# A change to a kernel

A Trainium2 kernel in raw Bass. Each change is traced through the code before it is run; then its result is given, and at the end why.

## The inputs

From the reference program:

~~~python
kernel_name = 'mk_vit_tower_cls_d1_tok_img256_r4_2c8682'
~~~

The reference program's inputs, by name, type and shape:

~~~text
x: float32 [16, 64, 56, 56]
cls_tok: float32 [1, 1, 64]
L0_tok_W1: float32 [576, 64]
L0_tok_b1: float32 [64]
L0_tok_W2: float32 [64, 576]
L0_tok_b2: float32 [576]
L0_tok_W3: float32 [576, 64]
L0_tok_b3: float32 [64]
L0_attn_A_diag: float32 [64]
L0_attn_B: float32 [64, 64, 2]
L0_attn_C: float32 [64, 64, 2]
L0_attn_D: float32 [64]
L0_attn_dt: float32 [64]
L0_ffn_W_gat: float32 [64, 16]
L0_ffn_att_src: float32 [4, 4]
L0_ffn_att_dst: float32 [4, 4]
L0_ffn_b_gat: float32 [16]
L0_ffn_ln_gamma: float32 [16]
L0_ffn_ln_beta: float32 [16]
L0_ffn_W1: float32 [4, 64, 128]
L0_ffn_b1: float32 [4, 128]
L0_ffn_W2: float32 [4, 128, 64]
L0_ffn_b2: float32 [4, 64]
L0_ffn_edge_index: int32 [2, 262144]
~~~

## The kernel

This version passes the check below. Parts that the changes do not touch are left out, as marked.

~~~python
import concourse.bass as bass
from concourse import mybir
from contextlib import ExitStack
f32 = mybir.dt.float32
i32 = mybir.dt.int32
bf16 = mybir.dt.bfloat16
ALU = mybir.AluOpType
ACT = mybir.ActivationFunctionType
AX = mybir.AxisListType
IMAGES, CH, SIDE = 16, 64, 56
TOKENS = SIDE * SIDE
SEQ = TOKENS + 1
NODES = IMAGES * SEQ
ROWS = 8
CHUNK = ROWS * SIDE
CHUNKS = TOKENS // CHUNK
STEPS = CHUNK + 1
PAD = SIDE + 2
TAPS = 9
FOLD = 4
FP = CHUNK // FOLD
HEADS, EXPERTS = 4, 4
HE = HEADS * EXPERTS
HIDDEN = 128
TW = HE + 2 * HEADS
VW = HEADS + HE
RW = 2 * HEADS + HE
GRAPH_NODES = 16 * 1024
EDGES = 262144
P = 128
COLS = EDGES // P
HALF = COLS // 2
KEY_BASE = 0x30000000
NODE_SHIFT = 14
NODE_MASK = (1 << NODE_SHIFT) - 1
SAMPLE = 32
SAMPLES = COLS // SAMPLE
GRAPH_IMAGES = -(-GRAPH_NODES // SEQ)
EPS = 1e-5
DENOM_EPS = 1e-16
BIG = 1.0e30
TAP_PAIRS = 4
TILES = 2 * TAP_PAIRS + 1
LAST_TILE = TILES - 1
SLOTS = 3
SLOT_ROWS = ROWS + 2
def run(image, first=0, last=CHUNKS):
    return [(image, c) for c in range(first, last)]
LANES = [run(0) + run(1) + run(2, 2) +
# ... lines 50 to 52 left out
NSTEP = len(LANES[0])
GRAPH_STEPS = 19
EMPTY = 4
TURNS = list(range(GRAPH_STEPS)) + [None] * EMPTY + list(range(GRAPH_STEPS, NSTEP)) + [None] * 4
assert len(LANES[1]) == NSTEP and sorted(LANES[0] + LANES[1]) == [(n, c) for n in range(IMAGES) for c in range(CHUNKS)]
def stored_after(j):
    nodes = set(range(0, NODES, SEQ))
    for lane in LANES:
        for image, c in lane[:j + 1]:
            n0 = image * SEQ + 1 + c * CHUNK
            nodes.update(range(n0, n0 + CHUNK))
    return {k for k in range(GRAPH_NODES // P) if nodes.issuperset(range(k * P, (k + 1) * P))}
TILES_AFTER = [sorted(stored_after(j) - (stored_after(j - 1) if j else set())) for j in range(GRAPH_STEPS)]
assert sum(len(t) for t in TILES_AFTER) == P
def spans(tiles):
    out = []
    for k in tiles:
        if out and out[-1][1] == k:
            out[-1][1] = k + 1
        else:
            out.append([k, k + 1])
    return out
SC = 128
SIZES = [SC] * (COLS // SC - 1) + [112, 16]
SCHUNKS = len(SIZES)
FROM = [sum(SIZES[:k]) for k in range(SCHUNKS)]
assert sum(SIZES) == COLS
def gathered(k):
    return 16 * sum(SIZES[k % 2:k + 1:2])
NO_EDGES = EDGES + P
NT = 512
FF = NT // P
PAIR = 2 * NT
OUT_PAIRS = -(-(NODES - GRAPH_NODES) // PAIR)
GRAPH_PAIRS = GRAPH_NODES // PAIR
PAIRS = OUT_PAIRS + GRAPH_PAIRS
GK = 89
GATE_BATCHES = [GRAPH_NODES, GRAPH_NODES + P * GK, NODES - P * GK]
NODE_BATCHES = [(0, 24), (24, 56), (56, 88), (88, 112), (112, 128)]
NB = 32
BACK = 8
AHEAD = 3
SORT_AT = 4
SEARCH_AT = 12
BUSY_FROM = 4
BUSY_COLS = 256
BUSY = 22
BUSY_ROWS = 4
BETWEEN = [lambda p: 0, lambda p: 11, lambda p: 3 * p, lambda p: 3 * p]
FIRST_SEARCHED = 112
STARTS_AT = 26
ENDS_AT = 22
RAW_AT = 26
PSUM_FROM = GRAPH_STEPS + 4
EARLY_STEPS = 17
SCAN_AFTER_TURN = {31: 0, 37: 1, 43: 2, 49: 3, 54: 4, 59: 5, 63: 6}
SCAN_AFTER_PAIR = {4: 7, 14: 8, 24: 9, 35: 10, 44: 11}
GROUP = 4
def turn_source(phase, back):
    src = 0
    for n in range(phase):
        src = 1 - src ^ n % 2
    return 1 - src ^ phase % 2 if back else src
SORTED_IN = 1 - turn_source(6, 1)
def wait(eng, sem, value):
    if value > 0:
        eng.wait_ge(sem, value)
def build(nc, x, cls_tok, tokW1, tokb1, tokW2, tokb2, tokW3, tokb3, A_diag, Bmat, Cmat, Dvec, dtv,
          W_gat, att_src, att_dst, b_gat, ln_gamma, ln_beta, W1, b1, W2, b2, edges, out):
    keys_d = nc.dram_tensor("keys_d", [P * SAMPLES, SAMPLE], f32, kind="Internal").ap()
    starts_d = nc.dram_tensor("starts_d", [GRAPH_NODES + 1, 1], i32, kind="Internal").ap()
    adst_d = nc.dram_tensor("adst_d", [EDGES + P, HEADS], f32, kind="Internal").ap()
    table = nc.dram_tensor("table", [NODES, TW], f32, kind="Internal").ap()
    h_tok = nc.dram_tensor("h_tok", [NODES, CH], f32, kind="Internal").ap()
    xnT = nc.dram_tensor("xnT", [CH, NODES], f32, kind="Internal").ap()
    partial = nc.dram_tensor("partial", [NO_EDGES + 1, RW], f32, kind="Internal").ap()
    outputs_d = nc.dram_tensor("outputs_d", [2 * GRAPH_PAIRS * P, FF * EXPERTS * CH], f32, kind="Internal").ap()
    gates = nc.dram_tensor("gates", [NODES, EXPERTS], f32, kind="Internal").ap()
    ctx = ExitStack()
    with ctx:
        def sb(name, shape, dt=f32):
            return ctx.enter_context(nc.sbuf_tensor(name, shape, dt))
        def sem(name):
            return ctx.enter_context(nc.semaphore(name))
# ... lines 137 to 178 left out
        HW = HEADS * SC
# ... lines 180 to 207 left out
        SB = SAMPLES // 4
# ... lines 209 to 213 left out
        ARENA = 28056
        arena = sb("arena", [P, ARENA])
        at = [0]
        def carve(shape, dt=f32, pool=arena, limit=ARENA):
            n = 1
            for d in shape:
# ... lines 220 to 231 left out
        def early(shape, dt=f32):
            return carve(shape, dt, early_words, HE * SC)
# ... lines 234 to 295 left out
        GATED = len(gated_y)
        ps = ctx.enter_context(nc.psum_tensor("ps", [P, 8 * NT]))
        def bank(n, k=1):
            return ps[:, n * NT:(n + k) * NT]
# ... lines 300 to 312 left out
        S = {n: sem(n) for n in names}
# ... lines 314 to 316 left out
        raws = [S["raw0"], S["raw1"]]
        gath = [[S["gath00"], S["gath01"]], [S["gath10"], S["gath11"]]]
        search = [S["search0"], S["search1"]]
        scattered = [S["scattered0"], S["scattered1"]]
        res_st = [S["res_st0"], S["res_st1"]]
# ... lines 322 to 324 left out
        yst = [S["yst0"], S["yst1"]]
        nrows = [[S["nrow00"], S["nrow01"]], [S["nrow10"], S["nrow11"]]]
        yin = [S[f"yin{n}"] for n in range(BACK)]
        WEIGHT_LOADS = 44
        FRONT_OVER = 4
        HALVES = 2 * OUT_PAIRS
# ... lines 331 to 333 left out
        off = bass.IndirectOffsetOnAxis
        def node_count(n, half, upto):
            return 16 * sum(j // GROUP % 2 == half for a, b in NODE_BATCHES[n % 2:n + 1:2] for j in range(a, min(b, upto)))
        def x_loads(s):
            return 10 + sum(2 for z in range(2) if LANES[z][s][1] in (0, CHUNKS - 1))
        def x_count(s):
            return 16 * sum(x_loads(t) for t in range(s % SLOTS, s + 1, SLOTS))
        def own_count(j):
            return 16 * sum(len(spans(TILES_AFTER[t])) for t in range(j % 2, j + 1, 2))
        def stage(turn, lag):
            return TURNS[turn - lag] if turn >= lag else None
        def begun(turn):
            return sum(s is not None for s in TURNS[:max(turn, 0)])
        def node_of(j, z):
            image, c = LANES[z][j]
            return image * SEQ + 1 + c * CHUNK
        def lower_upper(z):
            return slice(z * CH, (z + 1) * CH)
        def r3(ap):
            return ap.rearrange("p (r q) -> p r q", q=SIDE)
        def slot(tile, s):
            return tile[:, s % SLOTS, :].rearrange("p (r q) -> p r q", q=PAD)
        def tap_view(s, t):
            z, i = t % 2, t // 2
            if t == LAST_TILE:
                return r3(xc[:, s % SLOTS, :])
            if i == TAP_PAIRS - 1:
                return r3(xd[z][:, s % SLOTS, :])
            return slot(xa[z], s)[:, i:i + ROWS, 0:SIDE]
        def gate_of(s, t):
            return bank(1 + t % 3)[:, 0:CHUNK] if s >= PSUM_FROM else gate[t % 3]
        def pair_node(k):
            return (GRAPH_NODES + k * PAIR if k < OUT_PAIRS - 1 else
                    NODES - PAIR if k == OUT_PAIRS - 1 else (k - OUT_PAIRS) * PAIR)
        block = ctx.enter_context(nc.Block())
        @block.sync
        def _(sp):
# ... lines 371 to 374 left out
            def w(dst, src):
                n[0] += 1
                sp.dma_start(dst, src, allow_slow_non_contiguous=True).then_inc(S["weights_in"], 16)
# ... lines 378 to 408 left out
            def load_rows(s):
                for z in range(2):
# ... lines 411 to 414 left out
                    src = x[image, :, r0:r1, :]
                    va, done, h = slot(xa[z], s), xin[s % SLOTS], lower_upper(z)
                    vd, vc = r3(xd[z][:, s % SLOTS, :]), r3(xc[:, s % SLOTS, :])
                    top, bottom = int(c == 0), int(c == CHUNKS - 1)
                    right = slice(1, SIDE)
                    d(va[0:CH, rows, 1:1 + SIDE], src).then_inc(done, 16)
                    d(va[CH:P, rows, 0:SIDE], src).then_inc(done, 16)
                    d(vd[0:CH, top:ROWS, 0:SIDE - 1], x[image, :, r0:ROWS * c + ROWS - 1, right]).then_inc(done, 16)
                    d(vd[CH:P, :, 0:SIDE - 1], x[image, :, ROWS * c:ROWS * c + ROWS, right]).then_inc(done, 16)
                    d(vc[h, 0:ROWS - bottom, 0:SIDE - 1], x[image, :, ROWS * c + 1:r1, right]).then_inc(done, 16)
                    if top:
                        d(va[:, 0, :], zrow[:, :]).then_inc(done, 16)
                        d(vd[0:CH, 0, :], zrow[0:CH, 0:SIDE]).then_inc(done, 16)
                    if bottom:
                        d(va[:, SLOT_ROWS - 1, :], zrow[:, :]).then_inc(done, 16)
                        d(vc[h, ROWS - 1, :], zrow[h, 0:SIDE]).then_inc(done, 16)
            sp.wait_ge(S["pads_zero"], 1)
            for s in range(SLOTS):
# ... lines 433 to 441 left out
            def store_step(j):
                q = j % 2
                sp.wait_ge(S["tmH_out"], j + 1)
                sp.wait_ge(S["tmX_out"], j + 1)
                for z in range(2):
                    rows = slice(node_of(j, z), node_of(j, z) + CHUNK)
                    d(table[rows, :].rearrange("(p j) w -> p j w", j=FOLD),
                      t_out[q][0:FP, :, z * TW:(z + 1) * TW]).then_inc(tm_st[q], 16)
                    d(h_tok[rows, :].rearrange("(p j) w -> p j w", j=FOLD),
                      h_out[q][0:FP, :, lower_upper(z)]).then_inc(tm_st[q], 16)
                    d(xnT[:, rows], xn[q][lower_upper(z), :]).then_inc(tm_st[q], 16)
            def search_moves(s):
                if s == SEARCH_AT:
                    sp.wait_ge(S["starts_ready"], 1)
                    d(starts_d[0:GRAPH_NODES, :].rearrange("(p k) w -> p (k w)", p=P), found_i)\
                        .then_inc(S["starts_st"], 16)
                    d(starts_d[GRAPH_NODES:GRAPH_NODES + 1, :], ends_i[0:1, 0:1]).then_inc(S["starts_st"], 16)
                    sp.wait_ge(S["starts_st"], 32)
                    d(ends_i[:, :].rearrange("p (m j) -> p m j", j=FF), starts_d[1:GRAPH_NODES + 1, :]
                      .rearrange("(m p j) w -> p m (j w)", p=P, j=FF)).then_inc(S["ends_in"], 16)
                    d(starts_i.rearrange("p (m j) -> p m j", j=FF), starts_d[0:GRAPH_NODES, :]
                      .rearrange("(m p j) w -> p m (j w)", p=P, j=FF)).then_inc(S["ends_in"], 16)
            def load_own(j):
                q = j % 2
                sp.wait_ge(tm_st[q], 96 * (j // 2 + 1))
                if j >= 2:
                    wait(sp, own_in[q], own_count(j - 2))
                for k0, k1 in spans(TILES_AFTER[j]):
                    d(own_a[:, k0:k1, :], table[k0 * P:k1 * P, HE + HEADS:TW].rearrange("(k p) w -> p k w", p=P))\
                        .then_inc(own_in[q], 16)
            def load_raw(k):
                cols = slice(FROM[k] * HEADS, (FROM[k] + SIZES[k]) * HEADS)
                d(raw[k % 2][:, 0:SIZES[k], :].rearrange("p a b -> p (a b)"), adst_v[:, cols]).then_inc(raws[k % 2], 16)
            def scan_moves(k):
                sp.wait_ge(S["scan_used"], k + 1)
                d(partial_v[:, FROM[k] * RW:(FROM[k] + SIZES[k]) * RW],
                  ring[k % 2][:, 0:SIZES[k], :].rearrange("p a b -> p (a b)")).then_inc(res_st[k % 2], 16)
                if k + 2 < SCHUNKS:
                    load_raw(k + 2)
            sp.wait_ge(S["cls_st"], 48)
            for turn, s in enumerate(TURNS):
# ... lines 483 to 486 left out
                if j is not None:
                    store_step(j)
                if j is not None and 0 < j < GRAPH_STEPS:
                    load_own(j - 1)
                if j == GRAPH_STEPS - 1:
                    load_own(j)
                    sp.sem_inc(S["rows_ready"], 1)
                if s is not None and s + SLOTS < NSTEP:
                    sp.wait_ge(S["prod_done"], TILES * (s + 1))
                    load_rows(s + SLOTS)
                search_moves(s)
                if s == RAW_AT:
                    for done in scattered:
                        sp.wait_ge(done, 16 * P // 2)
                    load_raw(0)
                    load_raw(1)
# ... lines 503 to 520 left out
            def load_x(k):
                for z in range(2):
                    n0 = pair_node(k) + z * NT
                    d(xf[k % 2][lower_upper(z), :], xnT[:, n0:n0 + NT]).then_inc(ffx[k % 2], 16)
            def load_h(k):
                n0 = pair_node(k)
                d(hr[k % 2], h_tok[n0:n0 + PAIR, :].rearrange("(z p j) c -> p z j c", z=2, j=FF)).then_inc(ff[k % 2], 16)
                if k < OUT_PAIRS:
                    d(gf[k % 2], gates[n0:n0 + PAIR, :].rearrange("(z p j) c -> p z j c", z=2, j=FF))\
                        .then_inc(ff[k % 2], 16)
            def store_out(k):
                n0 = pair_node(k)
                if k < OUT_PAIRS:
                    sp.wait_ge(S["yo_done"], 2 * k + 2)
                else:
                    sp.wait_ge(S["halves_out"], 2 * (k - OUT_PAIRS) + 2)
                d(out[n0:n0 + PAIR, :].rearrange("(z p j) c -> p z j c", z=2, j=FF), yo[k % 2]).then_inc(ost[k % 2], 16)
# ... lines 538 to 541 left out
            for k in range(PAIRS):
# ... lines 543 to 545 left out
                if k < OUT_PAIRS:
# ... lines 547 to 549 left out
                    if k + 2 < OUT_PAIRS + 2:
                        load_h(k + 2)
                else:
                    for z in range(2):
                        hidx = 2 * (k - OUT_PAIRS) + z
# ... lines 555 to 560 left out
            def load_y(hidx):
                d(yback[hidx % BACK], outputs_d[hidx * P:(hidx + 1) * P, :]).then_inc(yin[hidx % BACK], 16)
            for hidx in range(BACK):
                load_y(hidx)
            for k in range(max(SCAN_AFTER_PAIR.values()) + 1, SCHUNKS - 1):
                scan_moves(k)
            sp.wait_ge(res_st[1 - last_ring], 16 * len(SIZES[1 - last_ring::2]))
            d(own.rearrange("p (m j) w -> p m (j w)", j=FF), table[0:GRAPH_NODES, :]
              .rearrange("(m p j) w -> p m (j w)", p=P, j=FF)).then_inc(S["rows_in"], 16)
# ... lines 570 to 584 left out
        def _(pool):
# ... lines 586 to 593 left out
            g.memset(center[:, :], 0.0)
            for t in (w1s, w2s, w3s):
                g.memset(t[:, :], 0.0)
            g.memset(wproj2[:, :], 0.0)
            g.memset(eps_c[:, :], EPS)
            g.memset(none[:, :], 0.0)
            g.iota(iota_i, pattern=[[1, P]], base=0, channel_multiplier=0)
            g.iota(node_i, pattern=[[1, P]], base=0, channel_multiplier=P)
            g.iota(part_i[:, :], pattern=[[1, 1]], base=0, channel_multiplier=1)
            g.drain()
            g.memset(none[:, 0:HEADS], -BIG)
            g.drain()
            for z in range(2):
                h = lower_upper(z)
                g.memset(mean[h, h], 1.0 / CH)
                g.memset(center[h, h], -1.0 / CH)
            g.drain()
            g.affine_select(out=ident[:, :], in_=ident[:, :], compare_op=ALU.not_equal, fill=1.0, base=0,
                            pattern=[[-1, P]], channel_multiplier=1)
            g.affine_select(out=shift, in_=shift, compare_op=ALU.not_equal, fill=1.0, base=1,
                            pattern=[[-1, P]], channel_multiplier=1)
            g.affine_select(out=below, in_=below, compare_op=ALU.not_equal, fill=1.0, base=-1,
                            pattern=[[-1, P]], channel_multiplier=1)
            g.affine_select(out=beyond, in_=beyond, compare_op=ALU.not_equal, fill=float(EDGES), base=1 - P,
                            pattern=[[1, 1]], channel_multiplier=1)
            g.affine_select(out=above, in_=above, compare_op=ALU.is_gt, fill=0.0, base=0,
                            pattern=[[1, P]], channel_multiplier=-1)
            g.drain()
            g.affine_select(out=center[:, :], in_=center[:, :], compare_op=ALU.not_equal,
                            fill=1.0 - 1.0 / CH, base=0, pattern=[[-1, P]], channel_multiplier=1)
            g.drain()
            g.nop().then_inc(S["consts"], 1)
            for t in (*xa, *xd, xc):
                g.memset(t, 0.0)
            g.memset(zrow[:, :], 0.0)
            for n in range(EXPERTS):
                g.memset(base[:, n:n + 1], float(EXPERTS - 1 - n))
            g.drain()
            g.nop().then_inc(S["pads_zero"], 1)
            def hold(done, value):
                pool.wait_ge(done, value)
                g.nop(nofuse=True)
            def group_landed(done, n):
                if n % GROUP == 0 and n >= 2 * GROUP:
                    m = n // GROUP
                    hold(done[m % 2], 16 * GROUP * (m // 2))
                return done[n // GROUP % 2]
            def node_group(n, j):
                half = j // GROUP % 2
                if j % GROUP == 0:
                    of = n if j - 2 * GROUP >= NODE_BATCHES[n][0] else n - 1
                    if of >= 0:
                        hold(nrows[of % 2][half], node_count(of, half, j - GROUP))
                return nrows[n % 2][half]
            def gather_group(k, i):
                half = i // GROUP % 2
                if i % GROUP == 0 and i >= 2 * GROUP:
                    hold(gath[k % 2][half], (gathered(k) - 16 * SIZES[k]) // 2 + 16 * (i // GROUP // 2 * GROUP))
                elif i % GROUP == 0 and k:
                    hold(gath[1 - k % 2][half], gathered(k - 1) // 2)
                return gath[k % 2][half]
            pool.wait_ge(S["keys_st"], 16)
            pool.wait_ge(S["search_ready"], 1)
            for k in range(P):
                done = group_landed(search, k)
                g.indirect_dma_start(out=blocks[:, k, :], out_offset=None, in_=keys_d[:, :],
                                     in_offset=off(ap=place[:, k:k + 1], axis=0)).then_inc(done, 16)
            pool.wait_ge(S["place_ready"], 1)
            pool.wait_ge(S["zeroed"], 32)
            def scatter(k, done):
                g.indirect_dma_start(out=adst_d, out_offset=off(ap=place[:, k:k + 1], axis=0),
                                     in_=own_a[:, k, :], in_offset=None).then_inc(done, 16)
            n = 0
            for j in range(EARLY_STEPS):
                wait(pool, own_in[j % 2], own_count(j))
                for k in TILES_AFTER[j]:
                    scatter(k, group_landed(scattered, n))
                    n += 1
            pool.wait_ge(S["rows_ready"], 1)
            g.indirect_dma_start(out=arow[:, :], out_offset=None, in_=table[0:GRAPH_NODES, :],
                                 in_offset=off(ap=idx[:, 0:1], axis=0)).then_inc(S["arow_in"], 16)
            for k in range(SCHUNKS):
                if k == 1:
                    for j in range(EARLY_STEPS, GRAPH_STEPS):
                        wait(pool, own_in[j % 2], own_count(j))
                        for tile_k in TILES_AFTER[j]:
                            scatter(tile_k, group_landed(scattered, n))
                            n += 1
                if k >= 2:
                    pool.wait_ge(res_st[k % 2], 16 * (k // 2))
                for j in range(FROM[k], FROM[k] + SIZES[k]):
                    done = gather_group(k, j - FROM[k])
                    g.indirect_dma_start(out=ring[k % 2][:, j - FROM[k], :], out_offset=None, in_=table[0:GRAPH_NODES, :],
                                         in_offset=off(ap=src_i[:, j:j + 1], axis=0)).then_inc(done, 16)
            for q in range(2):
                pool.wait_ge(res_st[q], 16 * len(SIZES[q::2]))
            g.indirect_dma_start(out=fix[:, :], out_offset=None, in_=partial[0:EDGES, :],
                                 in_offset=off(ap=idx[:, 1:2], axis=0)).then_inc(S["fix_in"], 16)
            pool.wait_ge(S["fixed_ready"], 1)
            g.indirect_dma_start(out=partial, out_offset=off(ap=idx[:, 2:3], axis=0), in_=fixed[:, :],
                                 in_offset=None).then_inc(S["fixed_st"], 16)
            pool.wait_ge(S["fixed_st"], 16)
            for n, (j0, j1) in enumerate(NODE_BATCHES):
                if n >= 2:
                    pool.wait_ge(S["node_used"], n - 1)
                for j in range(j0, j1):
                    done = node_group(n, j)
                    g.indirect_dma_start(out=nrow[n % 2][:, j - j0, :], out_offset=None, in_=partial[:, :],
                                         in_offset=off(ap=ends_i[:, j:j + 1], axis=0)).then_inc(done, 16)
        @block.tensor
        def _(pe):
# ... lines 705 to 707 left out
            N = IMAGES
# ... lines 709 to 724 left out
            def busy(b, n):
                for i in range(n):
                    mm(bank(b)[:, 0:BUSY_COLS], ident[:, :], w2[:, 0:BUSY_COLS], start=True, stop=True)
            def sort_turns():
# ... lines 729 to 735 left out
                for n in range(28):
                    phase, back, half = n // 4, n // 2 % 2, 1 - n % 2
                    busy(4 * back, BETWEEN[n % 4](phase))
                    pe.wait_ge(S["half_turned"] if back else S["sorted_part"], n // 4 * 2 + n % 2 + 1)
                    src = turn_source(phase, back)
                    for cb in range(half * 8, half * 8 + 8):
                        m = mm(bank(4 * back, 4)[:, cb * P:(cb + 1) * P], keys[src][:, cb * P:(cb + 1) * P],
                               ident[:, :], is_transpose=True)
# ... lines 744 to 746 left out
                for b in range(4):
                    pe.wait_ge(S["samples_ready"], b + 1)
                    for i in range(SB):
                        m = mm(bank(1)[:, 0:P], oh[b % 2][0][:, :, i], oh[b % 2][1][:, :, i],
                               start=b == 0 and i == 0, stop=b == 3 and i == SB - 1)
                    m.then_inc(S["samples_read"], 1)
                pe.wait_ge(S["rowbase_in"], 1)
# ... lines 754 to 759 left out
            def first_of_next_row(s):
                pe.wait_ge(S["starts_found"], 1)
                pe.wait_ge(S["hT_done"], s)
                mm(bank(4)[:, P:P + 1], below, start_f[:, 0:1], start=True, stop=True).then_inc(S["shifted"], 1)
            def turn_places():
                pe.wait_ge(S["place_f_ready"], 1)
                mm(bank(4)[:, 0:P], start_f, ident[:, :], is_transpose=True).then_inc(S["place_turned"], 1)
            def conv(s, turned):
                pe.wait_ge(xin[s % SLOTS], x_count(s))
                wait(pe, S["tmH_out"], turned)
                o = bank(0)[:, 0:CHUNK]
                for i in range(TAP_PAIRS):
                    for z in range(2):
                        mm(o[lower_upper(z), :], w1[:, i, :], tap_view(s, 2 * i + z), start=i == 0, stop=False,
                           skip_group_check=True)
                mm(o, w1s[:, :], tap_view(s, LAST_TILE), start=False, stop=True, skip_group_check=True)\
                    .then_inc(S["conv_done"], 1)
            def gate_pair(s, i):
                if i == 0:
                    pe.wait_ge(S["h1_done"], s + 1)
                wait(pe, S["prod_done"] if s >= PSUM_FROM else S["gate_done"], TILES * s + 2 * i - 1)
                for z in range(2):
                    mm(bank(1 + (2 * i + z) % 3)[:, 0:CHUNK], w2[lower_upper(z), i * P:(i + 1) * P],
                       h1[lower_upper(z), :], start=True, stop=True).then_inc(S["g_ps"], 1)
            def gate_last(s):
                pe.wait_ge(S["prod_done"] if s >= PSUM_FROM else S["gate_done"], TILES * s + LAST_TILE - 2)
                mm(bank(1 + LAST_TILE % 3)[:, 0:CHUNK], w2s[:, :], h1, start=True, stop=True).then_inc(S["g_ps"], 1)
            def project_pair(s, i, normed):
                if i == 0:
                    wait(pe, S["hT_done"], s)
                    wait(pe, S["ln2_done"], normed)
                pe.wait_ge(S["prod_done"], TILES * s + 2 * i + 2)
                for z in range(2):
                    mm(bank(4)[lower_upper(z), 0:CHUNK], w3[:, i, :], prod[:, 2 * i + z, :], start=i == 0, stop=False,
                       skip_group_check=True)
            def project_last(s):
                pe.wait_ge(S["prod_done"], TILES * s + TILES)
                mm(bank(4)[:, 0:CHUNK], w3s[:, :], prod[:, LAST_TILE, :], start=False, stop=True,
                   skip_group_check=True).then_inc(S["tok_done"], 1)
            conv(0, 0)
            for turn, s in enumerate(TURNS):
# ... lines 801 to 844 left out
                if j2 is not None:
                    pe.wait_ge(S["h2_done"], j2 + 1)
                    mm(bank(6)[:, 0:CHUNK], center[:, :], h2[j2 % 2], start=True, stop=True)\
                        .then_inc(S["cent2_done"], 1)
                if tok and s + 1 < NSTEP:
                    conv(s + 1, begun(turn - 3))
                if j2 is not None:
# ... lines 852 to 873 left out
            def hidden(k, ee):
                q = k % 2
                if ee == 0:
                    pe.wait_ge(ffx[q], 32 * (k // 2 + 1))
                wait(pe, S["hh_done"], EXPERTS * k + ee - 1)
                for z in range(2):
                    m = mm(hid[ee % 2][:, z * NT:(z + 1) * NT], fw1[lower_upper(z), ee, :], xf[q][lower_upper(z), :],
                           start=True, stop=True)
                m.then_inc(S["hid_done"], 1)
            def second(k, z):
                if z == 0:
                    pe.wait_ge(S["hh_done"], EXPERTS * k + EXPERTS)
                wait(pe, S["yT_done"], 2 * k + z)
                for ee in range(EXPERTS):
                    h, t = ee % 2, ee // 2
                    m = mm(sy[lower_upper(h), t * NT:(t + 1) * NT], fw2[:, ee, :], hh[k % 2][:, z, ee, :],
                           start=True, stop=True)
                m.then_inc(S["s_done"], 1)
            def turn(k, z):
                pe.wait_ge(S["yT_done"], 2 * k + z + 1)
                wait(pe, S["y_read"], 2 * k + z)
                for j in range(FF):
                    for t in range(2):
                        o = j * EXPERTS * CH + t * P
                        m = mm(yps[:, o:o + P], yT[z][:, t, j:NT:FF], ident[:, :], is_transpose=True)
                m.then_inc(S["y_done2"], 1)
# ... lines 900 to 935 left out
        def _(act):
# ... lines 937 to 942 left out
            N = IMAGES
# ... lines 944 to 956 left out
            def sort_copies():
                for phase in range(7):
                    for n, h in enumerate((1, 0)):
                        size = 2 ** (phase + 1)
                        cols = slice(h * HALF, (h + 1) * HALF)
                        act.wait_ge(S["turned"], 4 * phase + n + 1)
                        a(keys[turn_source(phase, 0)][:, cols].rearrange("p (m b) -> p m b", b=size)[:, :, size // 2:size],
                          bank(0, 4)[:, cols].rearrange("p (m b) -> p m b", b=size)[:, :, size // 2:size], ACT.Copy)\
                            .then_inc(S["upper_copied"], 1)
                    act.wait_ge(S["turned"], 4 * phase + 3)
                    a(keys[turn_source(phase, 1)][:, HALF:COLS], bank(4, 4)[:, HALF:COLS], ACT.Copy)\
                        .then_inc(S["upper_copied"], 1)
            def relu(s):
                act.wait_ge(S["conv_done"], s + 1)
                wait(act, S["g_ps"], TILES * s)
                a(h1, bank(0)[:, 0:CHUNK], ACT.Relu, bias=tb1[:, :]).then_inc(S["h1_done"], 1)
            def sigmoids(s, first, last):
                for t in range(first, last):
                    act.wait_ge(S["g_ps"], TILES * s + t + 1)
                    if s < PSUM_FROM:
                        wait(act, S["prod_done"], TILES * s + t - 2)
                    a(gate_of(s, t), bank(1 + t % 3)[:, 0:CHUNK], ACT.Sigmoid, bias=tb2[:, t // 2:t // 2 + 1])\
                        .then_inc(S["gate_done"], 1)
            def scan_exp(k):
                act.wait_ge(S["ex_in"], k + 1)
                n = SIZES[k]
                a(ex[:, :, :, 0:n], ex[:, :, :, 0:n], ACT.Exp).then_inc(S["ex_done"], 1)
            relu(0)
            for turn, s in enumerate(TURNS):
# ... lines 986 to 1027 left out
                if turn in SCAN_AFTER_TURN:
                    scan_exp(SCAN_AFTER_TURN[turn])
                if tok and s + 1 < NSTEP:
                    relu(s + 1)
                if tok:
# ... lines 1033 to 1038 left out
            def gate_fn(n, K, g):
                act.wait_ge(S["g_sq"], n + 1)
                a(r1[:, 0:K], r1[:, 0:K], ACT.Ln, scale=1.0 / HE, bias=eps_c[:, :])
                nc.scalar.drain()
                a(r1[:, 0:K], r1[:, 0:K], ACT.Exp, scale=-0.5).then_inc(S["g_std"], 1)
                act.wait_ge(S["g_e"], n + 1)
                a(g, g, ACT.Exp, scale=1.0 / HEADS).then_inc(S["g_ex"], 1)
# ... lines 1046 to 1050 left out
            def gelu(k, ee):
                act.wait_ge(S["hid_done"], EXPERTS * k + ee + 1)
                if ee == 0:
                    wait(act, S["s_done"], 2 * k - 2)
                a(hh[k % 2][:, :, ee, :], hid[ee % 2].rearrange("p (z n) -> p z n", z=2), ACT.Gelu,
                  bias=fb1[:, ee:ee + 1]).then_inc(S["hh_done"], 1)
            def with_bias(k, z):
                act.wait_ge(S["s_done"], 2 * k + z + 1)
                wait(act, S["y_done2"], 2 * k + z - 1)
                for t in range(2):
                    m = a(yT[z][:, t, :], sy[:, t * NT:(t + 1) * NT], ACT.Identity, bias=fb2[:, t:t + 1])
                m.then_inc(S["yT_done"], 1)
            def copy_out(k, z):
                m = k - OUT_PAIRS
                act.wait_ge(S["y_done2"], 2 * k + z + 1)
                wait(act, yst[z], 16 * m)
                a(ycopy[z], yps, ACT.Copy)
                nc.scalar.drain()
                nc.scalar.nop().then_inc(S["y_read"], 1)
                nc.scalar.nop().then_inc(S["y_copied"], 1)
# ... lines 1071 to 1097 left out
            def weights(n):
                j0, j1 = NODE_BATCHES[n]
                act.wait_ge(S["w_in"], n + 1)
                a(sw[:, :, 0:j1 - j0, :], sw[:, :, 0:j1 - j0, :], ACT.Exp).then_inc(S["w_ex"], 1)
            weights(0)
            for n, (j0, j1) in enumerate(NODE_BATCHES):
                gate_fn(len(GATE_BATCHES) + n, j1 - j0, g1[:, j0:j1, :])
                for hidx in range(j0 // FF, j1 // FF):
                    if n + 1 < len(NODE_BATCHES) and hidx == j1 // FF - AHEAD:
                        weights(n + 1)
                    k, z = OUT_PAIRS + hidx // 2, hidx % 2
# ... lines 1109 to 1114 left out
        def _(dve):
            v = nc.vector
            def seq(*ops):
                for op in ops:
                    op()
                    v.drain()
            def p_(n):
                return par[:, n:n + 1]
# ... lines 1123 to 1145 left out
            def exchange(src, dst, size, c0, n, mirrored=False, upper=None):
                halves = size // 2
                s4 = src[:, c0:c0 + n].rearrange("p (m b) -> p m b", b=size)
                h4 = s4 if upper is None else upper[:, c0:c0 + n].rearrange("p (m b) -> p m b", b=size)
                d4 = dst[:, c0:c0 + n].rearrange("p (m b) -> p m b", b=size)
                low, high = s4[:, :, 0:halves], h4[:, :, halves:size]
# ... lines 1152 to 1158 left out
            def stage_all(size, mirrored=False):
                exchange(keys[cur[0]], keys[1 - cur[0]], size, 0, COLS, mirrored)
                cur[0] = 1 - cur[0]
            def by_halves(sizes, after):
                first = cur[0]
                for h in (1, 0):
                    here = first
                    for size in sizes:
                        exchange(keys[here], keys[1 - here], size, h * HALF, HALF)
                        here = 1 - here
                    after(h, here)
                cur[0] = first if len(sizes) % 2 == 0 else 1 - first
            def signed(phase):
                def after(h, here):
                    cols = slice(h * HALF, (h + 1) * HALF)
                    v.tensor_scalar(keys[1 - here][:, cols], keys[here][:, cols], signs[:, phase + 1:phase + 2], None,
                                    ALU.mult).then_inc(S["sorted_part"], 1)
                return after
# ... lines 1177 to 1179 left out
            def sort_stages(n):
                for size, mirrored in early_stages[staged[0]:staged[0] + n]:
                    exchange(keys[cur[0]], keys[1 - cur[0]], size, 0, COLS, mirrored)
                    cur[0] = 1 - cur[0]
                    staged[0] += 1
            piece = [0]
            def sort_piece():
                size, mirrored = early_stages[staged[0]]
                cols = COLS // 2
                exchange(keys[cur[0]], keys[1 - cur[0]], size, piece[0] * cols, cols, mirrored)
                piece[0] += 1
                if piece[0] == 2:
                    piece[0] = 0
                    cur[0] = 1 - cur[0]
                    staged[0] += 1
# ... lines 1195 to 1259 left out
            N = IMAGES
# ... lines 1261 to 1276 left out
            def sort_rest():
# ... lines 1278 to 1280 left out
                for phase in range(7):
# ... lines 1282 to 1298 left out
                    if phase < 6:
                        by_halves([2 ** b for b in range(7, 0, -1)], signed(phase + 1))
                        cur[0] = 1 - cur[0]
                    else:
                        for b in range(7, 0, -1):
                            if b == BUSY_FROM:
# ... lines 1305 to 1332 left out
                dve.wait_ge(S["rowbase_done"], 1)
                v.tensor_copy(rowbase[:, :], bank(2)[:, 0:1])
                v.drain()
                seq(lambda: v.tensor_scalar(start_f, start_f, rowbase[:, 0:1], -1.0, ALU.add, ALU.add),
                    lambda: v.tensor_scalar(place[:, :], start_f, 0.0, None, ALU.max))
                v.nop().then_inc(S["search_ready"], 1)
                v.tensor_scalar(start_f, start_f, 0.0, None, ALU.max)
                v.tensor_copy(dst_f, dst_i)
                v.drain()
                v.nop().then_inc(S["prev_ready"], 1)
                v.tensor_copy(idx[:, 0:1], dst_f[:, 0:1])
                dve.wait_ge(S["prev_done"], 1)
                v.tensor_tensor(ns[:, 0:1], dst_f[:, 0:1], bank(0)[:, 0:1], ALU.is_equal)
                v.drain()
                v.nop().then_inc(S["prev_read"], 1)
                v.memset(ns[0:1, 0:1], 0.0)
            def segments():
                v.tensor_scalar(src_i[:, :], ki[SORTED_IN], NODE_MASK, None, ALU.bitwise_and)
                v.tensor_tensor(ns[:, 1:COLS], dst_f[:, 1:COLS], dst_f[:, 0:COLS - 1], ALU.is_equal)
                v.memset(car[:, :], 0.0)
                v.drain()
                v.memset(car[:, 0:HEADS], -BIG)
                v.drain()
            def first_starts():
                seq(lambda: v.tensor_tensor_scan(key, ns[:, :], ns[:, :], 1.0, ALU.mult, ALU.mult),
                    lambda: v.tensor_reduce(fs[:, :], key, AX.X, ALU.add),
                    lambda: v.tensor_reduce(hs[:, :], ns[:, :], AX.X, ALU.min),
                    lambda: v.tensor_scalar(hs[:, :], hs[:, :], -1.0, 1.0, ALU.mult, ALU.add),
                    lambda: v.tensor_scalar(idxf[:, 3:4], fs[:, :], 0.0, None, ALU.is_equal),
                    lambda: v.scalar_tensor_tensor(out=idxf[:, 0:1], in0=part_f[:, :], scalar=float(COLS), in1=fs[:, :],
                                                   op0=ALU.mult, op1=ALU.add),
                    lambda: v.tensor_tensor(idxf[:, 1:2], idxf[:, 0:1], idxf[:, 3:4], ALU.add),
                    lambda: v.tensor_scalar(idxf[:, 1:2], idxf[:, 1:2], -1.0, None, ALU.add),
                    lambda: v.tensor_scalar(idxf[:, 2:3], part_f[:, :], float(EDGES), None, ALU.add),
                    lambda: v.tensor_tensor(idxf[:, 2:3], idxf[:, 2:3], idxf[:, 1:2], ALU.subtract),
                    lambda: v.scalar_tensor_tensor(out=idxf[:, 2:3], in0=idxf[:, 2:3], scalar=idxf[:, 3:4],
                                                   in1=idxf[:, 1:2], op0=ALU.mult, op1=ALU.add),
                    lambda: v.tensor_copy(idx[:, 1:3], idxf[:, 1:3]))
            def keys_below(k0, k1):
                for done in search:
                    dve.wait_ge(done, 16 * k1 // 2)
                v.tensor_tensor(blocks[:, k0:k1, :], blocks[:, k0:k1, :], node_i[:, k0:k1].bitcast(f32).unsqueeze(2)
                                .broadcast_to([P, k1 - k0, SAMPLE]), ALU.is_lt)
                v.drain()
                v.tensor_reduce(incl[:, k0:k1], blocks[:, k0:k1, :], AX.X, ALU.add)
                v.drain()
            def node_starts():
                keys_below(FIRST_SEARCHED, P)
                seq(lambda: v.scalar_tensor_tensor(out=start_f, in0=start_f, scalar=float(SAMPLE),
                                                   in1=incl, op0=ALU.mult, op1=ALU.add))
                v.nop().then_inc(S["starts_found"], 1)
            def node_places():
                v.tensor_copy(found_i, start_f)
                v.memset(ends_i[0:1, 0:1], EDGES)
                v.tensor_tensor(incl[:, 0:P - 1], start_f[:, 1:P], start_f[:, 0:P - 1], ALU.is_equal)
                v.tensor_scalar(nb[:, :], start_f, -1.0, rowbase[:, 0:1], ALU.mult, ALU.add)
                dve.wait_ge(S["shifted"], 1)
                v.tensor_tensor(next_f[:, 0:1], bank(4)[:, P:P + 1], beyond, ALU.add)
                v.drain()
                v.nop().then_inc(S["starts_ready"], 1)
                seq(lambda: v.tensor_tensor(incl[:, P - 1:P], next_f[:, 0:1], start_f[:, P - 1:P], ALU.is_equal),
                    lambda: v.tensor_tensor(nb[:, :], nb[:, :], incl, ALU.mult),
                    lambda: v.tensor_tensor(start_f, start_f, nb[:, :], ALU.add))
                v.nop().then_inc(S["place_f_ready"], 1)
            def turned_places():
                dve.wait_ge(S["place_turned"], 1)
                v.tensor_copy(place[:, :], bank(4)[:, 0:P])
                v.drain()
                v.nop().then_inc(S["place_ready"], 1)
            def node_ends():
                dve.wait_ge(S["ends_in"], 32)
                seq(lambda: v.tensor_copy(incl, ends_i[:, :]),
                    lambda: v.tensor_copy(nb[:, :], starts_i),
                    lambda: v.tensor_tensor(nb[:, :], incl, nb[:, :], ALU.is_equal),
                    lambda: v.tensor_scalar(incl, incl, -1.0, None, ALU.add),
                    lambda: v.tensor_scalar(next_f, incl, -1.0, float(NO_EDGES), ALU.mult, ALU.add),
                    lambda: v.tensor_tensor(next_f, next_f, nb[:, :], ALU.mult),
                    lambda: v.tensor_tensor(incl, incl, next_f, ALU.add),
                    lambda: v.tensor_copy(ends_i[:, :], incl))
            def scan(k):
                q = k % 2
                n = SIZES[k]
                for done in gath[q]:
                    dve.wait_ge(done, gathered(k) // 2)
                dve.wait_ge(raws[q], 16 * (k // 2 + 1))
                rv = ring[q][:, 0:n, :].rearrange("p c w -> p w c")
# ... lines 1419 to 1461 left out
            def gated(s, first, last):
                for t in range(first, last):
                    dve.wait_ge(S["gate_done"], TILES * s + t + 1)
                    if t == 0:
                        wait(dve, S["tok_done"], s)
                    v.tensor_tensor(r3(prod[:, t, :]), tap_view(s, t), r3(gate_of(s, t)), ALU.mult)\
                        .then_inc(S["prod_done"], 1)
            def carry_of(j, z):
                image = LANES[z][j][0]
                return carry[:, 2 * image:2 * image + 2]
            rate_ps = bank(7)[:, CHUNK:CHUNK + 1]
            def scan_states(j, z, rate):
                image, c = LANES[z][j]
                init = carry_of(j, z) if c else start
                for n in range(2):
                    f = fin[2 * z + n]
                    v.tensor_tensor_scan(f, rate.broadcast_to([P, CHUNK]), f, init[:, n:n + 1], ALU.mult, ALU.add)
# ... lines 1479 to 1481 left out
            for turn, s in enumerate(TURNS):
# ... lines 1483 to 1518 left out
                if turn < SORT_AT:
                    sort_stages(2)
                if j1 is not None and not from_psum:
                    v.drain()
                    scan_states(j1, 0, p_(3))
                if tok:
                    gated(s, LAST_TILE, TILES)
                if turn < SORT_AT:
                    sort_stages(2)
                if j1 is not None and not from_psum:
                    scan_states(j1, 1, p_(3))
                if j0 is not None:
                    dve.wait_ge(S["std1_done"], j0 + 1)
                if s == PSUM_FROM:
                    v.tensor_copy(rate_ps, p_(3))
                if j1 is not None and from_psum:
                    v.drain()
                    for z in range(2):
# ... lines 1537 to 1563 left out
                if s == SEARCH_AT - 1:
                    v.tensor_scalar(rowbase[:, :], part_f[:, :], float(EDGES), None, ALU.add)
                    keys_below(0, FIRST_SEARCHED)
                if s == ENDS_AT:
                    node_ends()
# ... lines 1569 to 1574 left out
            def gate_fn(n, K, A1):
                T, G = th[:, 0:K, :], gt[:, 0:K, :]
                R, W = r1[:, 0:K], r2[:, 0:K, :]
                A2, A3 = g2[:, 0:K, :], g3[:, 0:K, :]
                def bc(t):
                    return t[:, :].unsqueeze(1).broadcast_to([P, K, HE])
# ... lines 1581 to 1686 left out
            for n, (k0, k1) in enumerate(NODE_BATCHES):
                K = k1 - k0
                nr = nrow[n % 2][:, 0:K, :]
                ks_n = slice(k0, k1)
                T = th[:, 0:K, :]
                old, new, summed = sw[:, 0, 0:K, :], sw[:, 1, 0:K, :], msum[:, 0:K, :]
                def heads(t):
                    return t.rearrange("p k (h x) -> p k h x", x=EXPERTS)
                def wide(t):
                    return t.unsqueeze(3).broadcast_to([P, K, HEADS, EXPERTS])
                for half in range(2):
                    dve.wait_ge(nrows[n % 2][half], node_count(n, half, k1))
                seq(lambda: v.tensor_tensor(new, nr[:, :, 0:HEADS], self_e[:, ks_n, :], ALU.max),
                    lambda: v.tensor_tensor(old, nr[:, :, 0:HEADS], new, ALU.subtract),
# ... lines 1701 to 1712 left out
                gate_fn(len(GATE_BATCHES) + n, K, g1[:, ks_n, :])
                for hidx in range(k0 // FF, k1 // FF):
                    dve.wait_ge(yin[hidx % BACK], 16 * (hidx // BACK + 1))
                    wait(dve, S["halves_summed"], hidx - GATED + 1)
# ... lines 1717 to 1723 left out
_TAP_ORDER = [0, 1, 3, 4, 6, 7, 2, 5, 8]
def kernel(**inputs):
# ... lines 1726 to 1729 left out
    def by_tap(w):
        r = w.reshape(CH, TAPS, -1).transpose(1, 0, 2)[_TAP_ORDER]
        return np.ascontiguousarray(r.reshape(TAPS * CH, -1))
# ... lines 1733 to 1752 left out
    args = [nc.dram_tensor("in_" + k, a.shape, mybir.dt.from_np(a.dtype), kind="ExternalInput").ap()
            for k, a in arrays.items()]
    args.append(nc.dram_tensor("out", [NODES, CH], f32, kind="ExternalOutput").ap())
# ... lines 1756 to 1759 left out
~~~

## The check

Each version is built for the chip and then run in the instruction-level simulator with its race detector on. The run must end, and the outputs must be finite and agree with the reference within bounds. A version can fail by a data race, a semaphore race, a deadlock, NaN or inf, wrong values, a read of memory that it has not written, or a refusal by the build. The simulator fills memory that was never written with NaN and refuses most reads of bytes that still belong to an earlier tile.

## Change 1, to the kernel above

~~~diff
--- before.py
+++ after.py
@@ -630,32 +630,16 @@
                 g.memset(base[:, n:n + 1], float(EXPERTS - 1 - n))
             g.drain()
             g.nop().then_inc(S["pads_zero"], 1)
-            def hold(done, value):
-                pool.wait_ge(done, value)
-                g.nop(nofuse=True)
             def group_landed(done, n):
-                if n % GROUP == 0 and n >= 2 * GROUP:
-                    m = n // GROUP
-                    hold(done[m % 2], 16 * GROUP * (m // 2))
                 return done[n // GROUP % 2]
             def node_group(n, j):
-                half = j // GROUP % 2
-                if j % GROUP == 0:
-                    of = n if j - 2 * GROUP >= NODE_BATCHES[n][0] else n - 1
-                    if of >= 0:
-                        hold(nrows[of % 2][half], node_count(of, half, j - GROUP))
-                return nrows[n % 2][half]
+                return nrows[n % 2][j // GROUP % 2]
             def gather_group(k, i):
-                half = i // GROUP % 2
-                if i % GROUP == 0 and i >= 2 * GROUP:
-                    hold(gath[k % 2][half], (gathered(k) - 16 * SIZES[k]) // 2 + 16 * (i // GROUP // 2 * GROUP))
-                elif i % GROUP == 0 and k:
-                    hold(gath[1 - k % 2][half], gathered(k - 1) // 2)
-                return gath[k % 2][half]
+                return gath[k % 2][i // GROUP % 2]
             pool.wait_ge(S["keys_st"], 16)
             pool.wait_ge(S["search_ready"], 1)
             for k in range(P):
-                done = group_landed(search, k)
+                done = search[int(k >= FIRST_SEARCHED)]
                 g.indirect_dma_start(out=blocks[:, k, :], out_offset=None, in_=keys_d[:, :],
                                      in_offset=off(ap=place[:, k:k + 1], axis=0)).then_inc(done, 16)
             pool.wait_ge(S["place_ready"], 1)
@@ -1369,8 +1353,7 @@
                                                    in1=idxf[:, 1:2], op0=ALU.mult, op1=ALU.add),
                     lambda: v.tensor_copy(idx[:, 1:3], idxf[:, 1:3]))
             def keys_below(k0, k1):
-                for done in search:
-                    dve.wait_ge(done, 16 * k1 // 2)
+                dve.wait_ge(search[int(k0 >= FIRST_SEARCHED)], 16 * (k1 - k0))
                 v.tensor_tensor(blocks[:, k0:k1, :], blocks[:, k0:k1, :], node_i[:, k0:k1].bitcast(f32).unsqueeze(2)
                                 .broadcast_to([P, k1 - k0, SAMPLE]), ALU.is_lt)
                 v.drain()
~~~

### Trace

1. The diff, hunk by hunk.
   - Pool hunk, helpers: `hold` goes. `group_landed`, `node_group` and `gather_group` keep only their choice of semaphore (`scattered`, `nrows`, `gath`).
   - Pool hunk, search loop: the semaphore becomes `search[int(k >= FIRST_SEARCHED)]` in place of alternating groups of four. It gathers into `blocks[:, k, :]` with offsets from `place`.
   - DVE hunk: `keys_below(k0, k1)` waits on one search semaphore for `16 * (k1 - k0)`.
   No shape, tile, bank or address changes.

2. Search counts. FIRST_SEARCHED is 112, so k = 0..111 increments `search[0]` and k = 112..127 increments `search[1]`. The totals are 16*112 = 1792 and 16*16 = 256. `keys_below(0, FIRST_SEARCHED)` picks index int(0 >= 112) = 0 and waits for 1792. `keys_below(FIRST_SEARCHED, P)` picks index 1 and waits for 256. Each wait asks for the whole total of its semaphore. No proper subset of the increments can meet it, and all of them are issued. That matches the Trainium skill's DMA page, where only the full count says the data landed when several DMAs in flight share a semaphore.

3. Would the old halves have needed the holds? Formerly both search semaphores were awaited at 16*112//2 = 896 while groups 28..31 could add to them. `hold` at n = 112 required 896 on `search[0]` first, and at n = 116 required 896 on `search[1]`. With the holds gone, that partial wait would be ambiguous. The new split removes the partial wait, so this is closed by the DVE hunk.

4. Does anything overwrite `place` or `blocks` too soon? The gathers read `place[:, k:k + 1]`. The next printed overwrite is `turned_places`, a DVE copy out of `bank(4)`. It waits `place_turned`, which PE raises after `place_f_ready`. DVE raises that in `node_places`, which uses the `start_f` that `node_starts` computed from `incl`. By then DVE has waited 1792 in the earlier call (at `s == SEARCH_AT - 1`) and 256 in `node_starts`. All 128 gathers have landed. Between the two calls DVE touches only `blocks[:, 0:112, :]`, while columns 112..127 may still be arriving. Those are disjoint bytes.

5. Scatters. n runs 0..127 and the index is n // 4 % 2: n = 0..3 on 0, n = 4..7 on 1, n = 64..67 (group 16) on 0, n = 124..127 (group 31) on 1. Each semaphore gets 64 DMAs, 1024 in all. SP waits `16 * P // 2` = 1024 on both before `load_raw(0)`, which is again the full total. The sources are safe: each `own_a` column is awaited through `own_in` before its scatter, and `load_own` writes every column once. `place` is awaited through `place_ready`.

6. Can two scatters, now all in flight together, write the same row of `adst_d`? A non-empty node writes its own first-edge position, which differs from node to node. An empty node is moved to `rowbase`, set as `part_f + EDGES`, before the PE transpose. Node k*128 + q therefore goes to row EDGES + k, and only DMA k uses that row. Repeats stay inside one DMA, as they did before. The zero fill is ordered by `zeroed` at 32. No write collision appears between scatters.

7. Table gathers. There are 15 chunks of 128, then 112 and 16, so 17 in all. Each half of a chunk holds 64, 56 or 8 DMAs, since 112 is 28 groups and 16 is 4 groups.
   - k = 0: `gath[0]` halves reach 1024 each; `scan(0)` waits `gathered(0) // 2` = 1024.
   - k = 1 uses `gath[1]` and `ring[1]`, independent of chunk 0.
   - k = 2: Pool first waits `res_st[0]` at 16. SP raises that after `scan_used`, whose place in `scan` is left out; the store reads what the scan made. Then the halves go 1024 to 2048.
   - k = 8: `res_st[0]` at 64, halves to 5*1024 = 5120.
   - k = 16: `res_st[0]` at 128, halves 8192 + 128 = 8320, equal to `gathered(16) // 2`.
   Could chunk k + 2 fill the count of chunk k's wait? Its increments are issued only after `res_st[k % 2]` has counted chunk k's store, and the store follows the scan that waited. The ring buffer's reuse is ordered by the same wait. The deleted `hold` on the preceding chunk added nothing to either.

8. Node batches. They are 24, 32, 32, 24 and 16 columns. Batch 0 covers groups 0..5, so 12 DMAs (192) on each half of `nrows[0]`. Batch 2 covers groups 14..21, four per half, so 16 more DMAs and 448 each. Batch 4 is groups 28..31, 8 more and 576. DVE waits `node_count(n, half, k1)`, the running total: 192, 448, 576 for that parity, and 256 then 448 for batches 1 and 3. Batch 2 is held by `node_used` >= 1 and batch 4 by >= 3, so an increment from the next use of a pair cannot meet the earlier wait. The raising line of `node_used` is not printed; its value and the buffer's reuse point to the end of use of batch n - 2.

9. Did the holds order anything else in passing? They left the last two groups of a run unawaited, so no later code could rest on them for the whole of a run. The stores are awaited through `res_st`, which `fix` waits on, and the `partial` scatter through `fixed_st`, untouched.

10. Does the unbounded queue matter? Up to 128 indirect DMAs of 128 rows may now be outstanding. The Trainium skill's hang page warns that too many descriptors for the Pool queue's SBUF carveout can hang. It gives no number of DMAs, nor whether issue stalls until space returns. Stalling would only delay, since the DMAs need no later Pool instruction to drain. This stays a residual risk, not a traced fault.

11. Deadlock by waits: the diff removes Pool waits and both changed DVE waits are reachable totals. No new operand is introduced.

12. Weighing: no fault follows from the printed lines. The riskiest new access is DVE's read of `blocks[:, 0:112, :]` while the last sixteen gathers are in flight; `dve.wait_ge(search[int(k0 >= FIRST_SEARCHED)], 16 * (k1 - k0))` closes it. Queue depth is the remaining doubt, and a hang would be its form. The forecast is a pass.

Verdict before the run: it passes the check (chance of passing: 72 in 100).

### Result

The version passed the check. It also gave the right result on a Trainium2 chip.

## Why change 1 passed

A near version failed with a semaphore race:

~~~text
SemaphoreRace: DVE (I-21829) waits for semaphore $127 search0 >= 896, which can be met by Pool (I-1909) (incremented it to 16), Pool (I-1912) (incremented it to 32), Pool (I-1915) (incremented it to 48), Pool (I-1918) (incremented it to 64), Pool (I-1933) (incremented it to 80), Pool (I-1936) (incremented it to 96), Pool (I-1939) (incremented it to 112), Pool (I-1942) (incremented it to 128), Pool (I-1957) (incremented it to 144), Pool (I-1960) (incremented it to 160), Pool (I-1963) (incremented it to 176), Pool (I-1966) (incremented it to 192), Pool (I-1981) (incremented it to 208), Pool (I-1984) (incremented it to 224), Pool (I-1987) (incremented it to 240), Pool (I-1990) (incremented it t [cut]
~~~

From that version to this one:

~~~diff
--- before.py
+++ after.py
@@ -640,5 +640,5 @@
             pool.wait_ge(S["search_ready"], 1)
             for k in range(P):
-                done = group_landed(search, k)
+                done = search[int(k >= FIRST_SEARCHED)]
                 g.indirect_dma_start(out=blocks[:, k, :], out_offset=None, in_=keys_d[:, :],
                                      in_offset=off(ap=place[:, k:k + 1], axis=0)).then_inc(done, 16)
@@ -1354,6 +1354,5 @@
                     lambda: v.tensor_copy(idx[:, 1:3], idxf[:, 1:3]))
             def keys_below(k0, k1):
-                for done in search:
-                    dve.wait_ge(done, 16 * k1 // 2)
+                dve.wait_ge(search[int(k0 >= FIRST_SEARCHED)], 16 * (k1 - k0))
                 v.tensor_tensor(blocks[:, k0:k1, :], blocks[:, k0:k1, :], node_i[:, k0:k1].bitcast(f32).unsqueeze(2)
                                 .broadcast_to([P, k1 - k0, SAMPLE]), ALU.is_lt)
~~~

The place most easily broken is the first `keys_below`, which DVE runs while Pool may still be gathering columns 112 to 127. Without `hold`, nothing on Pool separates the gathers that this wait needs from later ones.

The near version kept `done = group_landed(search, k)` and `dve.wait_ge(done, 16 * k1 // 2)`. For k1 = 112 that is 896 on each semaphore. But all 128 gathers put 64 DMAs, 1024, on each, so groups 28 and 30 could also add to `search0` before the wait was met. The message names this: `search0 >= 896`, "which can be met by" a list of Pool increments.

This version sends k = 0..111 to `search[0]` and the last 16 to `search[1]`. The line `dve.wait_ge(search[int(k0 >= FIRST_SEARCHED)], 16 * (k1 - k0))` then asks for 1792 and 256, the full total of each, so no other increment can stand in. The rule is the message's, and agrees with the Trainium skill's DMA page, where two DMAs in flight sharing a semaphore can meet a wait before the earlier one has landed.

The other helpers lose their holds too, but their printed waits ask for everything issued so far: 1024 for the scatters, `gathered(k) // 2` with `res_st` between uses, and `node_count` up to k1 with `node_used` between uses.

The trace in hindsight. The forecast was right. Steps 2 and 3 decided it: step 3 named the very partial wait, 896 on shared semaphores, that the near version's message reports, and step 2 showed full totals.

Step 9 is false: "They left the last two groups of a run unawaited". `gather_group` and `node_group` held on the previous run's halves as well, for example `hold(gath[1 - k % 2][half], gathered(k - 1) // 2)`, so a chunk's last groups were awaited when the next chunk began. The conclusion stands, since steps 7 and 8 rest on `res_st` and `node_used`.

Step 7 leaned on `scan_used` and step 8 on `node_used`, whose raising lines are left out. The result settles both, and step 10's queue-depth doubt is settled for this kernel by the chip run. On step 10's "Up to 128": Pool issues chunks 0 and 1 with no wait for either chunk's gathers, so the printed waits alone do not limit how many of those indirect DMAs are in flight.

To carry over. When throttling waits are removed from a stream of DMAs that alternate over shared semaphores, check every consumer's wait against all increments that can now be in flight. A wait for part of the stream needs its own semaphore whose full total it asks for, or something that holds back the later increments, as the wait on `res_st` does here.
